# A change to a kernel

A Trainium2 kernel in Tile. Each change is traced through the code before it is run; then its result is given, and at the end why.

## The inputs

From the reference program:

~~~python
kernel_name = 'mk_gnn_resnorm_d2_gnn_r32_e14e48'
~~~

The reference program's inputs, by name, type and shape:

~~~text
x: float32 [3125, 64]
src: int32 [100000]
dst: int32 [100000]
edge_attr_3: float32 [100000, 3]
edge_weight1: float32 [100000, 1]
L0_gnn_Wi: float32 [128, 64]
L0_gnn_bi: float32 [128]
L0_gnn_Wq: float32 [4, 128, 128]
L0_gnn_bq: float32 [4, 128]
L0_gnn_Wk: float32 [4, 128, 128]
L0_gnn_bk: float32 [4, 128]
L0_gnn_Wv: float32 [4, 128, 128]
L0_gnn_bv: float32 [4, 128]
L0_gnn_Ws: float32 [4, 128, 128]
L0_gnn_bs: float32 [4, 128]
L0_gnn_Wbeta: float32 [4, 1, 384]
L0_gnn_ln_g: float32 [4, 128]
L0_gnn_ln_b: float32 [4, 128]
L0_gnn_W1: float32 [4, 512, 128]
L0_gnn_b1: float32 [4, 512]
L0_gnn_W2: float32 [4, 128, 512]
L0_gnn_b2: float32 [4, 128]
L0_gnn_Wo: float32 [64, 128]
L0_gnn_bo: float32 [64]
L1_gnn_mw1: float32 [144, 128]
L1_gnn_mb1: float32 [128]
L1_gnn_mw2: float32 [128, 64]
L1_gnn_mb2: float32 [64]
L1_gnn_uw1: float32 [128, 64]
L1_gnn_ub1: float32 [64]
L1_gnn_uw2: float32 [64, 64]
L1_gnn_ub2: float32 [64]
L1_gnn_ln_g: float32 [64]
L1_gnn_ln_b: float32 [64]
~~~

## The kernel

This version passes the check below. Parts that the changes do not touch are left out, as marked.

~~~python
from contextlib import ExitStack
import concourse.bass as bass
import concourse.tile as tile
from concourse import mybir
from concourse.masks import make_identity
from concourse._compat import with_exitstack
F32 = mybir.dt.float32
BF16 = mybir.dt.bfloat16
I32 = mybir.dt.int32
AF = mybir.ActivationFunctionType
ALU = mybir.AluOpType
AX = mybir.AxisListType
ET = mybir.EngineType
# ... lines 14 to 17 left out
NT = (N + P - 1) // P
# ... lines 19 to 43 left out
DT = 4
# ... lines 45 to 74 left out
def counting_sort(tc, k, dst, dst_c, src_c, w_c, ed_d):
    nc = tc.nc
    with tc.tile_pool(name="sort", bufs=1) as one, tc.tile_pool(name="sortw", bufs=3) as work, \
            tc.tile_pool(name="sortd", bufs=1, space=DRAM) as dram, \
            tc.tile_pool(name="sortp", bufs=1, space=PSUM) as ps1, \
            tc.tile_pool(name="sortq", bufs=4, space=PSUM) as ps4:
# ... lines 81 to 138 left out
        before = one.tile([EP, EP], F32, name="before")
# ... lines 140 to 160 left out
                same = work.tile([EP, EP], F32, name="same")
# ... lines 162 to 164 left out
                at = work.tile([EP, NT], F32, name="at")
# ... lines 166 to 168 left out
            slot = work.tile([EP, GC], I32, name="slot")
# ... lines 170 to 177 left out
def order_edges(tc, k, edges, dst, dst_c, src_c, w_c, dram):
    nc = tc.nc
    ed_d = dram.tile([ER, 3 * P], I32, name="ed_d")
    with tc.tile_pool(name="order", bufs=1) as one, \
            tc.tile_pool(name="orderp", bufs=1, space=PSUM) as ps:
# ... lines 183 to 199 left out
def sort_edges(tc, k, ed_d, keep, dram, keep2):
    nc = tc.nc
    tg = keep.tile([1, NCP // IC], I32, name="tg")
    src_i = keep.tile([P, NCP], I32, name="src_i")
    dloc = keep.tile([P, NCP], F32, name="dloc")
# ... lines 205 to 208 left out
    goes_on = keep.tile([1, NBAT], F32, name="goes_on")
# ... lines 210 to 216 left out
    with tc.tile_pool(name="sort2", bufs=1) as one, tc.tile_pool(name="sort2w", bufs=2) as work, \
            tc.tile_pool(name="sort2p", bufs=2, space=PSUM) as ps, \
            tc.tile_pool(name="sort2q", bufs=1, space=PSUM) as ps1:
# ... lines 220 to 248 left out
        before = one.tile([T1, 1], F32, name="before")
        nc.vector.tensor_scalar(node, node, low_b[:T1], None, op0=ALU.is_lt, op1=ALU.add,
                                accum_out=before)
        nc.vector.scalar_tensor_tensor(before, at_f, float(IS), before, op0=ALU.mult, op1=ALU.add)
# ... lines 253 to 391 left out
        n_bad = keep.tile([1, 1], I32, name="n_bad")
# ... lines 393 to 417 left out
        begins = one.tile([P, nb, IS + 1], BF16, name="begins")
# ... lines 419 to 429 left out
        chain = one.tile([1, NBAT, 2, IB + 1], BF16, name="chain")
# ... lines 431 to 455 left out
class Maxima:
    def __init__(self, tc, k, s, keep, ps, work):
        self.tc, self.k, self.s, self.ps, self.work = tc, k, s, ps, work
        nc = tc.nc
        self.rows = [keep.tile([1, HEADS, IB + 1], F32, name=f"rows{i}") for i in range(2)]
        nc.vector.memset(self.rows[0], -BIG)
        self.into = [keep.tile([1, IB, HEADS], F32, name=f"into{i}") for i in range(2)]
# ... lines 463 to 480 left out
        nc, work = self.tc.nc, self.work
        rows, after = self.rows[n % 2], self.rows[(n + 1) % 2]
        begins = work.tile([P, IS + 1], BF16, name="begins")
        nc.sync.dma_start(begins, bcast(self.s["begins_d"][n * IB:, :],
                                        [[IS + 1, IB], [0, HEADS], [1, IS + 1]]))
        chain = work.tile([1, 2, HEADS * (IB + 1)], BF16, name="chain")
# ... lines 487 to 490 left out
        at = work.tile([P, IC, P], F32, name="at", bufs=1)
# ... lines 492 to 553 left out
def tile_numbers(nc, tg, g, engines):
    i = g * GC // IC
    _, v = nc.values_load_multi_w_load_instructions(
        tg[0:1, i:i + TB], engines=engines, min_val=0, max_val=NT - 1,
# ... lines 558 to 561 left out
def node_rows(nc, s, g, work, bufs=2):
    row = work.tile([P, GS], BF16, name="hrow", bufs=bufs)
    nc.sync.dma_start(row, bcast(s["drow_d"][g * GC:, :], [[0, P], [1, GS]]))
    return row
def hot_rows(nc, k, row, work, bufs=2):
# ... lines 567 to 569 left out
def hot_cols(nc, k, s, g, work, bufs=2):
# ... lines 571 to 583 left out
def row_tile(nc, pool, row, name, bufs=None):
# ... lines 585 to 589 left out
def edge_sums(tc, k, s, a, ng, beside, early, kept, keep, work, ps, pm):
    nc = tc.nc
    acc = a["acc"]
    maxima = Maxima(tc, k, s, keep, pm, work)
# ... lines 594 to 598 left out
    def fetch(g):
        if kept == "load":
# ... lines 601 to 604 left out
    def one_hot(g):
        if kept != "load":
            hots[g] = hot_rows(nc, k, rows.pop(g), work)
        if kept == "store":
            nc.sync.dma_start(a["hrows_d"][g], hots[g])
    def columns(g):
        if kept == "load":
            cols[g] = work.tile([P, GC, P], F32, name="hcols", bufs=4)
            nc.sync.dma_start(cols[g], a["hcols_d"][g])
    def select(g):
        if g % GT == 0:
            tn["PE"] = tile_numbers(nc, s["tg"], g, [ET.PE])
        hot = hots.pop(g)
        qs[g] = ps.tile([P, GC, HID], F32, name="q_ps", bufs=2)
        for x, c in enumerate(ORDER):
            nc.tensor.matmul(qs[g][:, x, :], hot[:, c * P:(c + 1) * P],
                             a["q"][:, bass.ds(tn["PE"][item_of(g, c)], 1), :], start=True,
# ... lines 622 to 649 left out
    def weights(g):
# ... lines 651 to 657 left out
        if kept != "load":
            cols[g] = hot_cols(nc, k, s, g, work)
        if kept == "store":
# ... lines 661 to 670 left out
    def add(g):
        n, b = divmod(g, GB)
        if g % GT == 0:
            tn["DVE"] = tile_numbers(nc, s["tg"], g, [ET.DVE])
        if b == 0 and n:
            o = acc[:, bass.ds(tn["DVE"][item_of(g, 0)], 1), :, :].rearrange(
# ... lines 677 to 679 left out
        for c in range(0, GC, IC):
            o = acc[:, bass.ds(tn["DVE"][item_of(g, c)], 1), :, :].rearrange(
# ... lines 682 to 685 left out
    def others(upto):
        nonlocal done
        upto = max(done, int(upto))
        for step in beside[done:upto]:
# ... lines 690 to 692 left out
    at_once = min(14, len(beside))
    per_turn = (len(beside) - at_once) / (ng + 4)
# ... lines 695 to 697 left out
    for g in turns:
# ... lines 699 to 703 left out
        if early and early[0][0] <= g:
            early.pop(0)[1]()
# ... lines 706 to 715 left out
    for _, step in early:
        step()
PAIRS = [(0, 2), (1, 3), (4, 6), (5, 7)]
NS = 4
def dense_steps(tc, k, s, a, keep, work, ps):
# ... lines 721 to 723 left out
    units = [(d, pair) for d in range(DT) for pair in PAIRS]
    live = {}
    dense = keep.tile([P, DT, HEADS, DX], F32, name="dense")
    av = ps.tile([P, len(PAIRS), P], F32, name="av", bufs=1)
    nc.vector.memset(av, 0.0)
    def scores(u, j):
        d, pair = units[u]
        c, n = chunks[j]
        if j == 0:
            live[u] = dict(mx=work.tile([P, 2, len(chunks)], F32, name="mx"), sm=[], s_ps={},
                           t_ps={}, pt={})
        mask = work.tile([P, NS * P], F32, name="mask", bufs=2)
        nc.sync.dma_start(mask[:, :n * P], s["mask_d"][d, :, c * P:(c + n) * P])
        s_ps = [ps.tile([P, NS * P], F32, name=f"d_ps{i}", bufs=1) for i in range(2)]
        for i, h in enumerate(pair):
            r = slice(h // 2 * 32, h // 2 * 32 + 32)
            nc.tensor.matmul(s_ps[i][:, :n * P], qz[r, h % 2, d * P:(d + 1) * P],
                             kt[r, c * P:(c + n) * P], start=True, stop=True)
        live[u]["s_ps"][j] = s_ps, mask
    def masked(u, j):
        n = chunks[j][1]
        s_ps, mask = live[u]["s_ps"].pop(j)
        sm = work.tile([P, 2, NS * P], F32, name="sm", bufs=9)
        live[u]["sm"].append(sm)
        for i in range(2):
            nc.vector.tensor_tensor_reduce(
                out=sm[:, i, :n * P], in0=s_ps[i][:, :n * P], in1=mask[:, :n * P], scale=1.0,
                scalar=-3.0e38, op0=ALU.add, op1=ALU.max, accum_out=live[u]["mx"][:, i, j:j + 1])
    def maxima(u):
        top = work.tile([P, 2], F32, name="dtop")
        nc.vector.tensor_reduce(top, live[u]["mx"], axis=AX.X, op=ALU.max)
        nc.vector.tensor_scalar(top, top, -1e20, -1.0 / DH ** 0.5, op0=ALU.max, op1=ALU.mult)
        live[u]["top"] = top
    def exps(u, j, i):
        n = chunks[j][1]
        sm = live[u]["sm"][j]
        nc.scalar.activation(sm[:, i, :n * P], sm[:, i, :n * P], AF.Exp,
                             scale=1.0 / DH ** 0.5, bias=live[u]["top"][:, i:i + 1])
    def turn(u, i):
        t_ps = ps.tile([P, 2, 2, P], F32, name="pt_ps", bufs=1)
        for x in range(min(2, NT - 2 * i)):
            t = 2 * i + x
            sm = live[u]["sm"][t // NS]
            for y in range(2):
                nc.tensor.transpose(t_ps[:, x, y, :], sm[:, y, t % NS * P:(t % NS + 1) * P],
                                    k.ident)
        live[u]["t_ps"][i] = t_ps
    def turned(u, i):
        n = min(2, NT - 2 * i)
        pt = work.tile([P, 2, 2, P], F32, name="pt")
        nc.scalar.copy(pt[:, :n], live[u]["t_ps"].pop(i)[:, :n])
        live[u]["pt"][i] = pt
    def weigh(u, i):
        d, pair = units[u]
        pt = live[u]["pt"].pop(i)
        for x in range(min(2, NT - 2 * i)):
            t = 2 * i + x
            for y, h in enumerate(pair):
                r = (2 * x + y) * 32
                nc.tensor.matmul(av[r:r + DX, u % len(PAIRS), :], v[:, t, h, :], pt[:, x, y, :],
                                 start=(i == 0), stop=(t + 2 >= NT))
    def result(d):
        out = work.tile([P, len(PAIRS), P], F32, name="dout", bufs=1)
        nc.scalar.copy(out, av)
        t_ps = ps.tile([P, len(PAIRS), 2, 2, 32], F32, name="pt_ps", bufs=1)
        for j in range(len(PAIRS)):
            nc.tensor.transpose(t_ps[:, j].rearrange("p x y d -> p (x y d)"), out[:, j, :],
                                k.ident)
        o = dense[:, d].rearrange("p (a y b) d -> p a b y d", a=2, b=2)
        for a_ in range(2):
            nc.scalar.copy(o[:, a_], t_ps[:, 2 * a_:2 * a_ + 2, 0, :, :DX])
            nc.vector.tensor_add(o[:, a_], o[:, a_], t_ps[:, 2 * a_:2 * a_ + 2, 1, :, :DX])
    NH = (NT + 1) // 2
    NC_ = len(chunks)
    def slot(i):
        def due(at, count, step):
            u, j = divmod(i - at, 15)
            if 0 <= u < len(units) and j < count:
                step(u, j)
        due(19, NH, weigh)
        due(0, 2 * NC_, lambda u, j: scores(u, j // 2) if j % 2 == 0 else None)
        due(18, NH, turned)
        due(15, 2 * NC_, lambda u, j: exps(u, j // 2, j % 2))
        due(17, NH, turn)
        due(1, 2 * NC_, lambda u, j: masked(u, j // 2) if j % 2 == 0 else None)
        due(14, 1, lambda u, j: maxima(u))
        due(19 + NH, 1, lambda u, j: result(units[u][0]) if u % len(PAIRS) == len(PAIRS) - 1
            else None)
        due(19 + NH, 1, lambda u, j: live.pop(u))
    return dense, [lambda i=i: slot(i) for i in range(15 * (len(units) - 1) + 20 + NH)]
def count_edges(tc, k, s, mask_d, first, minus, beside, then):
    nc = tc.nc
    cnt, iota = first
    with tc.tile_pool(name="countw", bufs=3) as work, \
            tc.tile_pool(name="countp", bufs=2, space=PSUM) as ps:
        done = 0
        ls, ws, cs, at = {}, {}, {}, {}
        def sources(i):
            j = CF - C0 + i * IC
            far = work.tile([P, IC, P], F32, name="far")
            for c in range(IC):
                nc.scalar.activation(far[:, c], iota[:, :P], AF.Square,
                                     bias=s["last"][:, 0, j + c:j + c + 1])
            ls[i] = work.tile([P, IC, P], BF16, name="hot_l")
            nc.scalar.activation(ls[i], far, AF.Relu, scale=-1.0, bias=k.ones[:, 0:1])
        def places(i):
            j = CF - C0 + i * IC
            ws[i] = work.tile([P, IC, NT * DW], BF16, name="hot_w")
            for c in range(IC):
                nc.vector.tensor_scalar(ws[i][:, c], iota, s["last"][:, 1, j + c:j + c + 1], None,
                                        op0=ALU.is_equal)
        def product(i):
            cs[i] = ps.tile([P, NT, DW], F32, name="c_ps")
            l, w = ls.pop(i), ws.pop(i)
            for c in range(IC):
                nc.tensor.matmul(cs[i].rearrange("p t w -> p (t w)"), l[:, c], w[:, c],
                                 start=(c == 0), stop=(c == IC - 1))
        def add(i):
            if i % TB == 0:
                n = min(TB, CI - i)
                j = (CF - C0) // IC + i
                _, at["v"] = nc.values_load_multi_w_load_instructions(
                    s["window"][0:1, j:j + n], engines=[ET.DVE], min_val=0, max_val=DT * P - DW,
                    skip_runtime_bounds_check_because="windows are clamped when computed")
            o = cnt[:, :, bass.ds(at["v"][i % TB], DW)]
            nc.vector.tensor_add(o, o, cs.pop(i))
        for i in range(-2, CI + 1):
            for ahead, step in ((2, sources), (1, places), (0, product), (-1, add)):
                if 0 <= i + ahead < CI:
                    step(i + ahead)
            upto = max(0, len(beside) * (i + 1) // CI)
            for step in beside[done:upto]:
                step()
            done = upto
        then()
        for d in range(DT):
            for t in range(0, NT, GC):
                n = min(GC, NT - t)
                t_ps = ps.tile([P, GC, P], F32, name="ct_ps")
                for i in range(n):
                    nc.tensor.transpose(t_ps[:, i, :], cnt[:, t + i, d * P:(d + 1) * P], k.ident)
                none = work.tile([P, GC, P], F32, name="none")
                nc.vector.tensor_scalar(none[:, :n], t_ps[:, :n], 1.0, -BIG, op0=ALU.is_lt,
                                        op1=ALU.mult)
                log = work.tile([P, GC, P], F32, name="log")
                nc.scalar.activation(log[:, :n], t_ps[:, :n], AF.Relu, bias=minus)
                nc.scalar.activation(log[:, :n], log[:, :n], AF.Ln, bias=k.ones[:, 0:1])
                nc.vector.scalar_tensor_tensor(none[:, :n], log[:, :n], DH ** 0.5, none[:, :n],
                                               op0=ALU.mult, op1=ALU.add)
                nc.sync.dma_start(mask_d[d, :, t * P:(t + n) * P],
                                  none[:, :n].rearrange("p i e -> p (i e)"))
def counters(tc, pool):
    nc = tc.nc
    cnt = pool.tile([P, NT, DT * P], F32, name="cnt")
    nc.gpsimd.memset(cnt, 0.0)
    iota_i = pool.tile([P, NT * DW], I32, name="iota_i")
    nc.gpsimd.iota(iota_i, pattern=[[1, NT * DW]], base=0, channel_multiplier=0)
    iota = pool.tile([P, NT * DW], BF16, name="iota_b")
    nc.vector.tensor_copy(iota, iota_i)
    return cnt, iota
BLOCKS = [range(t, min(t + GC, NT)) for t in range(0, NT, GC)]
def mixing(tc, l, a, work, b):
    nc = tc.nc
    tiles = BLOCKS[b]
    n = len(tiles)
    ts = slice(tiles[0], tiles[0] + n)
    out = a["acc"][:, ts, :, :DH]
    x = {}
    def small(name):
        x[name] = work.tile([P, GC], F32, name=name)[:, :n]
        return x[name]
    def wide(t):
        return t.rearrange("p t (h d) -> p t h d", d=DH)
    def load():
        for name, table in (("xr", a["xr_d"]), ("h", a["h_d"])):
            x[name] = work.tile([P, GC, HID], F32, name="mix_" + name)[:, :n]
            nc.sync.dma_start(x[name], table[:, ts, :])
    def divide():
        rden = work.tile([P, GC, HEADS], F32, name="rden")[:, :n]
        nc.vector.tensor_scalar_add(rden, a["acc"][:, ts, :, DH], 1e-16)
        nc.vector.reciprocal(rden, rden)
        o = out.rearrange("p t h d -> p (t h) d")
        nc.vector.tensor_mul(o, o, rden.rearrange("p t h -> p (t h)").unsqueeze(2).to_broadcast(
            [P, n * HEADS, DH]))
    def gate():
        logit = small("beta")
        for i in range(n):
            xw = work.tile([P, HEADS, DH], F32, name="mix_xw")
            nc.vector.tensor_tensor_reduce(
                out=xw, in0=out[:, i], in1=a["w_out"][l % 2].rearrange("p (h d) -> p h d", d=DH),
                scale=1.0, scalar=0.0, op0=ALU.mult, op1=ALU.add, accum_out=logit[:, i:i + 1])
        nc.vector.tensor_add(logit, logit, a["logit_xr"][:, ts])
        nc.vector.tensor_sub(wide(x["xr"]), wide(x["xr"]), out)
    def power():
        nc.scalar.activation(x["beta"], x["beta"], AF.Exp, scale=-1.0)
        nc.vector.tensor_add(wide(x["h"]), wide(x["h"]), out)
    def mix():
        beta = x["beta"]
        nc.vector.tensor_scalar_add(beta, beta, 1.0)
        nc.vector.reciprocal(beta, beta)
        for i in range(n):
            nc.vector.scalar_tensor_tensor(x["h"][:, i, :], x["xr"][:, i, :], beta[:, i:i + 1],
                                           x["h"][:, i, :], op0=ALU.mult, op1=ALU.add)
    def moments():
        mv = x["mv"] = work.tile([P, GC, 2], F32, name="mv")
        for i in range(n):
            bs = work.tile([P, 6], F32, name="bs", bufs=4)
            nc.vector.bn_stats(bs, x["h"][:, i, :])
            nc.vector.bn_aggr(mv[:, i, :], bs)
    def root():
        mean = x["mv"][:, :n, 0]
        inverse_root(nc, work, x["mv"][:, :n, 1], small("rstd"))
        nc.vector.scalar_tensor_tensor(mean, mean, -1.0, x["rstd"], op0=ALU.mult, op1=ALU.mult)
    def scale():
        for i, t in enumerate(tiles):
            nc.scalar.activation(mixed(a, t), x["h"][:, i, :], AF.Identity,
                                 scale=x["rstd"][:, i:i + 1], bias=x["mv"][:, i, 0:1])
    return [load, lambda: None, divide, gate, power, mix, moments, root, scale]
def mixed(a, t):
    return a["acc"][:, t].rearrange("p h d -> p (h d)")[:, :HID]
def attention(tc, k, s, a, l):
    nc = tc.nc
    nc.gpsimd.memset(a["acc"], 0.0)
    def pools(name, groups, dense):
        with tc.tile_pool(name=name + "k", bufs=1) as keep, \
                tc.tile_pool(name=name + "w", bufs=2) as work, \
                tc.tile_pool(name=name + "m", bufs=1) as mw, \
                tc.tile_pool(name=name + "p", bufs=1, space=PSUM) as ps:
            if dense:
# ... lines 953 to 960 stand in the diff
                                                    for step in mixing(tc, l, a, mw, b)],
                          None, keep, work, ps, ps)
    with tc.If(s["general"] == 0) as arm:
        pools("some", SPG, True)
    with arm.Else():
        pools("all", NG, False)
def project(tc, k, a, ht, work, ps, tiles):
    nc = tc.nc
    wcat, bcat = a["wcat"], a["bcat"]
    n = len(tiles)
    t0 = tiles[0]
    for i, t in enumerate(tiles):
        p_ps = ps.tile([P, 2 * HID], F32, name="p_ps")
        nc.tensor.matmul(p_ps, ht[:, i * P:(i + 1) * P], wcat[:, :2 * HID], start=True, stop=True)
        kv = work.tile([P, 2 * HID], F32, name="kv", bufs=3)
        nc.vector.tensor_add(kv, p_ps, bcat[:, :2 * HID])
        nc.sync.dma_start(a["kv_d"][t * P:(t + 1) * P, :], kv)
        nc.scalar.copy(a["v"][:, t, :, :DH], kv[:, HID:].rearrange("p (h d) -> p h d", d=DH))
    x_ps = ps.tile([P, GC * P], F32, name="x_ps", bufs=1)
    nc.tensor.matmul(x_ps[:, :n * P], wcat[:, :HID], ht[:, :n * P], start=True, stop=True)
    nc.scalar.activation(a["kt"][:, t0 * P:(t0 + n) * P], x_ps[:, :n * P], AF.Identity,
                         bias=a["bqk"][:, 0:1])
def project_rest(tc, k, a, ht, work, ps, tiles):
    nc = tc.nc
    wcat, bcat = a["wcat"], a["bcat"]
    n = len(tiles)
    t0 = tiles[0]
    ts = slice(t0, t0 + n)
    xr = work.tile([P, GC, HID], F32, name="xr")
    for i, t in enumerate(tiles):
        p_ps = ps.tile([P, 2 * HID], F32, name="p_ps")
        nc.tensor.matmul(p_ps, ht[:, i * P:(i + 1) * P], wcat[:, 2 * HID:], start=True, stop=True)
        nc.vector.tensor_add(a["q"][:, t, :], p_ps[:, :HID], bcat[:, 2 * HID:3 * HID])
        nc.vector.tensor_add(xr[:, i, :], p_ps[:, HID:], bcat[:, 3 * HID:])
    if t0 == 0:
        x_ps = ps.tile([P, GC * P], F32, name="x_ps", bufs=1)
        nc.tensor.matmul(x_ps[:, :DT * P], wcat[:, 2 * HID:3 * HID], ht[:, :DT * P],
                         start=True, stop=True)
        for j in range(2):
            nc.vector.tensor_scalar(a["qz"][:, j, :], x_ps[:, :DT * P], a["bqk"][:, 1:2],
                                    a["odd"][:, j:j + 1], op0=ALU.add, op1=ALU.mult)
    t_ps = ps.tile([P, GC, P], F32, name="t_ps")
    for i in range(n):
        nc.tensor.transpose(t_ps[:, i, :], ht[:, i * P:(i + 1) * P], k.ident)
    h = work.tile([P, GC, P], F32, name="h_out")
    nc.scalar.copy(h[:, :n], t_ps[:, :n])
    nc.sync.dma_start(a["h_d"][:, ts, :], h[:, :n])
    nc.sync.dma_start(a["xr_d"][:, ts, :], xr[:, :n])
    for i, t in enumerate(tiles):
        row_sum(nc, work, xr[:, i, :], a["w_xr"], a["logit_xr"][:, t:t + 1])
def row_sum(nc, work, x, w, out):
    xw = work.tile([P, HID], F32, name="xw")
    nc.vector.tensor_tensor_reduce(out=xw, in0=x, in1=w, scale=1.0, scalar=0.0, op0=ALU.mult,
                                   op1=ALU.add, accum_out=out)
AHEAD = 5
def gather_rows(nc, s, a, g):
    gather(nc, s, a["kv_d"], g, a["kvg"][g % AHEAD], ORDER)
def out_of_first(tc, k, w, a, ht, work, ps, tiles):
    nc = tc.nc
    n = len(tiles)
    y_ps = ps.tile([P, GC, 64], F32, name="x_ps", bufs=1)
    for i in range(n):
        nc.tensor.matmul(y_ps[:, i, :], ht[:, i * P:(i + 1) * P], a["wo"], start=True, stop=True)
    xs = a["x1"][:, tiles[0]:tiles[0] + n, :]
    nc.vector.tensor_add(xs, xs, y_ps[:, :n, :])
def message_inputs(tc, k, a, work, ps, tiles):
    nc = tc.nc
    n = len(tiles)
    t0 = tiles[0]
    ts = slice(t0, t0 + n)
    t_ps = ps.tile([P, GC, P], F32, name="t_ps")
    for i, t in enumerate(tiles):
        nc.tensor.transpose(t_ps[:64, i, :], a["x1"][:, t, :], k.ident)
    xt = a["xt"][:, t0 * P:(t0 + n) * P]
    nc.scalar.copy(xt, t_ps[:64, :n].rearrange("p i e -> p (i e)"))
    at = work.tile([P, GC, HID], F32, name="at")
    for i in range(n):
        ab_ps = ps.tile([P, 2 * HID], F32, name="p_ps")
        nc.tensor.matmul(ab_ps, xt[:, i * P:(i + 1) * P],
                         a["mab"].rearrange("p j f -> p (j f)"), start=True, stop=True)
# ... lines 1041 to 1081 left out
def node_stage(tc, k, s, w, l, a, dram):
    nc = tc.nc
    with tc.tile_pool(name="nodeo", bufs=1) as wp, tc.tile_pool(name="nodew", bufs=2) as work, \
            tc.tile_pool(name="nodem", bufs=3) as mw, \
            tc.tile_pool(name="nodep", bufs=2, space=PSUM) as ps:
# ... lines 1087 to 1157 left out
def networks(tc, k, w, consts, dram, out):
# ... lines 1159 to 1164 left out
    with tc.tile_pool(name="net0", bufs=1) as hp:
# ... lines 1166 to 1190 left out
        with tc.tile_pool(name="in0", bufs=1) as one, tc.tile_pool(name="in0w", bufs=2) as work:
# ... lines 1192 to 1213 left out
            with tc.tile_pool(name="in0p", bufs=1, space=PSUM) as ps:
# ... lines 1215 to 1217 left out
        with tc.tile_pool(name="net0acc", bufs=1) as ap:
# ... lines 1219 to 1234 left out
def messages(tc, k, s, a, m, groups, work, ps, each):
    nc = tc.nc
    acc = m["acc"]
    ng = len(groups)
# ... lines 1239 to 1252 left out
    def before(g):
        if g % GT == 0:
            tn["PE"] = tile_numbers(nc, s["tg"], g, [ET.PE])
# ... lines 1256 to 1264 left out
        for c in range(GC):
            nc.tensor.matmul(sums[g][:, c, :], h[:, c * P:(c + 1) * P],
                             a["q"][:, bass.ds(tn["PE"][item_of(g, c)], 1), :],
# ... lines 1268 to 1279 left out
    def add(g):
        if g % GT == 0:
            tn["DVE"] = tile_numbers(nc, s["tg"], g, [ET.DVE])
        s_ps = sums.pop((g, "s"))
        for c in range(0, GC, IC):
            o = acc[:, bass.ds(tn["DVE"][item_of(g, c)], 1), :]
# ... lines 1286 to 1288 left out
    for g in range(-3, ng + 3):
        for at, step in steps:
            if 0 <= g + at < ng:
                step(groups[g + at])
# ... lines 1293 to 1300 left out
        x["some"] = work.tile([P, GC], F32, name="some")
        nc.vector.tensor_scalar_min(x["some"][:, :n], acc[:, :, HID], 1.0)
# ... lines 1303 to 1358 left out
def second_network(tc, k, s, w, a, out):
# ... lines 1360 to 1363 left out
    with tc.tile_pool(name="net1", bufs=1) as wp:
# ... lines 1365 to 1387 left out
        def stage(name, groups, early):
            with tc.tile_pool(name=name + "w", bufs=3) as work, \
                    tc.tile_pool(name=name + "u", bufs=2) as uw, \
                    tc.tile_pool(name=name + "p", bufs=1, space=PSUM) as ps:
                todo = [step for b in early for step in update(tc, k, a, m, uw, ps, b, out)]
# ... lines 1393 to 1395 left out
                messages(tc, k, s, a, m, range(groups), work, ps, each)
                late = [b for b in BLOCKS if b not in early]
# ... lines 1398 to 1454 left out
~~~

## The check

Each version is built for the chip and then run in the instruction-level simulator with its race detector on. The run must end, and the outputs must be finite and agree with the reference within bounds. A version can fail by a data race, a semaphore race, a deadlock, NaN or inf, wrong values, a read of memory that it has not written, or a refusal by the build. The simulator fills memory that was never written with NaN and refuses most reads of bytes that still belong to an earlier tile. Tile gives a tile its slot at its first write; tiles of one tag take their slots in the order in which the code first writes them, while other ready work may be reordered; a deadlock over slots is found when the kernel is built.

## Change 1, to the kernel above

~~~diff
--- before.py
+++ after.py
@@ -953,8 +953,9 @@
                 early = [(upto * IC // GC + LAG + 2, step) for b, upto in DONE.items()
                          for step in mixing(tc, l, a, mw, b)]
                 sums, beside = dense_steps(tc, k, s, a, keep, work, ps)
-                edge_sums(tc, k, s, a, groups, beside, early, "load" if l else "store", keep,
-                          work, ps, ps)
+                with tc.manual_schedule(engines={ET.PE, ET.Activation, ET.DVE}):
+                    edge_sums(tc, k, s, a, groups, beside, early, "load" if l else "store", keep,
+                              work, ps, ps)
                 nc.vector.tensor_copy(a["acc"][:, :DT], sums)
             else:
                 edge_sums(tc, k, s, a, groups, [], [(groups + LAG + 2, step) for b in DONE
~~~

### Trace

1. The diff has one hunk. In the `dense` arm of `pools`, the call of `edge_sums` is wrapped in `tc.manual_schedule(engines={ET.PE, ET.Activation, ET.DVE})`. No shape, tag, index or bank changes. What changes is ordering: instructions traced on those three engines, including the `beside` and `early` closures, should keep the order of the code. Every value of `l` takes this arm. `nc.sync` loads are not in the set.

2. Ordinary data dependencies: can code order alone put a reader before its writer? `masked` follows `scores` by one slot, `maxima` comes at 14, `exps` at 15, `turn` at 17, `turned` at 18 and `weigh` at 19. Every reader is traced after its writer, so no value is missing. Tile still generates the semaphores, so the wrapper removes no wait and adds no unordered access.

3. Slots for `d_ps0` and `d_ps1`, `bufs=1`: scores are written at offsets 0, 2, 4 and read by `masked` at 1, 3, 5. One tile is read out before the next is first written. No cycle here.

4. Slots for `sm`, `bufs=9`: chunk j is first written at 1 + 2j and last read by `turn` at 17 + 2j + 1 = 18 + 2j. With seven chunks, allocations 1, 3, 5, 7, 9, 11, 13, 16 are live before chunk 0 is released at 18, where `turn` precedes `masked`. That is eight of nine. `dtop` is used from 14 to at most 28 and written again at 29. Both fit in code order.

5. The bank `av`, `bufs=1`: `result` for a unit ending a group is at 19 + NH. The next unit's first `weigh` is at 34 relative to it. It precedes that overwrite when NH is at most 14.

6. The tag `pt_ps`, `bufs=1`, has two writers: `turn` and `result`. Within one unit, `turn` runs at 17 to 16 + NH and `turned` empties each tile one slot later. `due(18, NH, turned)` stands before `due(17, NH, turn)`, so that rotation works in order.

7. Can `result` ask for `pt_ps` while a turn of the next unit holds it? The next unit's turn 0 is at 15 + 17 = 32, and `result` is at 19 + NH. They meet if NH is at least 13. The definitions of N and `chunks` are left out. The printed period bounds them: `divmod(i - at, 15)` with count `2 * NC_` and `maxima` at 14 fits at most seven chunks of NS = 4 tiles; scores then occupy 0 to 12, masked 1 to 13, and maxima exactly 14. That fit suggests NT from 25 to 28, hence NH of 13 or 14, though it does not prove it. With six chunks, NH is at most 12 and `result` falls at 31, before turn 0.

8. Trace NH = 13 for unit 3, the first with `u % 4 == 3`. Slot 45 + 32 = 77 runs `turn(4, 0)`, then `result(0)`. PE order is transposes of turn 0 into `pt_ps`, then the transposes of `result` into a second `pt_ps` tile. The second needs the slot, which is freed by `nc.scalar.copy(pt[:, :n], live[u]["t_ps"].pop(i)[:, :n])`, traced in slot 78. Activation order is `nc.scalar.copy(out, av)`, then `nc.scalar.copy(o[:, a_], t_ps[...])`, then that `turned` copy. The second copy waits for the `result` transposes, which wait for the slot, which waits for the third copy. This is a cycle.

9. Does NH = 14 avoid it? Slot 78 runs `turned(4, 0)`, then `turn(4, 1)`, then `result`. Tile 1 is held and its `turned` copy is in slot 79. The same cycle closes.

10. Without the wrapper the `turned` copy depends only on the transposes of `turn` and on a free `pt` buffer, so the scheduler can place it ahead of the copies in `result`. The fixed Activation order takes that freedom away.

11. The remaining orders in `edge_sums` (main turns, `Maxima`) are largely left out and cannot be settled. Mixing steps on DVE and Activation are traced load before divide before gate, which agrees with their data.

12. Weighing: no race or wrong value follows from a stricter order. The one fault met is the circular wait over `pt_ps` at the first `result`, which a build would find on every schedule if NH is 13 or 14. The uncertainty is the unprinted NT; with NH of 12 or less the hand pipeline would hold. A deadlock is the likelier forecast.

Verdict before the run: it deadlocks (chance of passing: 36 in 100).

### Result

The version deadlocked.

~~~text
DeadlockException: Deadlock detected!
Tile mix_xr_22919 (needed by I-22920, InstDMACopy from kernel.py::900) is waiting for a slot of tag 'mix_xr' (without tag= or offset=, a tile's tag is its name) of pool 'somem' (bufs=1); all of that tag's slots are held by mix_xr_20614.
Tile mix_h_22921 (needed by I-22922, InstDMACopy from kernel.py::900) is waiting for a slot of tag 'mix_h' (without tag= or offset=, a tile's tag is its name) of pool 'somem' (bufs=1); all of that tag's slots are held by mix_h_20616.
Tile begins_20316 (needed by I-20317, InstDMACopy from kernel.py::484) is waiting for a slot of tag 'begins' (without tag= or offset=, a tile's tag is its name) of pool 'somew' (bufs=2); all of that tag's slots are held by begins_18981, begins_19648.
Tile mask_19288 (needed by I-19289, InstDMACopy from kernel.py::736) is waiting for a slot of tag 'mask' (without tag= or offset=, a tile's tag is its name) of pool 'somew' (bufs=2); all of that tag's slots are held by mask_19119, mask_19211.
Tile chain_20995 (needed by I-20996, InstDMACopy from kernel.py::488) is waiting for a slot of tag 'chain' (without tag= or offset=, a tile's tag is its name) of pool 'somew' (bufs=2); all of that tag's slots are held by chain_19650, chain_20318.
Tile pt_ps_19133 (needed by I-19134, InstMatmult from kernel.py::790) is waiting for a slot of tag 'pt_ps' (without tag= or offset=, a tile's tag is its name) of pool 'somep' (bufs=1); all of that tag's slots are held by pt_ps_19126.
Tile hrow_19349 (needed by I-19350, InstDMACopy from kernel.py::564) is waiting for a slot of tag 'hrow' (without tag= or offset=, a tile's tag is its name) of pool 'somew' (bufs=3); all of that tag's slots are held by hrow_19112, hrow_19200, hrow_19277.
If the tiles on a line above must be live at the same time, raise bufs= for their tag or give some of them another tag.
  line 1453, in kernel: with tile.TileContext(nc) as tc:
~~~

## Trying a fix

Step 8 (step 9 if NH is 14) found it: `pt_ps_19133`, needed at line 790 by the transposes in `result`, waits for `pt_ps_19126`, the next unit's `turn` tile, under `bufs=1`. The repair must trace `result` after `turned` but before `turn`.

~~~diff
--- before.py
+++ after.py
@@ -805,9 +805,9 @@
         due(18, NH, turned)
         due(15, 2 * NC_, lambda u, j: exps(u, j // 2, j % 2))
+        due(19 + NH, 1, lambda u, j: result(units[u][0]) if u % len(PAIRS) == len(PAIRS) - 1
+            else None)
         due(17, NH, turn)
         due(1, 2 * NC_, lambda u, j: masked(u, j // 2) if j % 2 == 0 else None)
         due(14, 1, lambda u, j: maxima(u))
-        due(19 + NH, 1, lambda u, j: result(units[u][0]) if u % len(PAIRS) == len(PAIRS) - 1
-            else None)
         due(19 + NH, 1, lambda u, j: live.pop(u))
     return dense, [lambda i=i: slot(i) for i in range(15 * (len(units) - 1) + 20 + NH)]
~~~

With NH 13, `result` takes `pt_ps` before turn 0; with NH 14, it takes the slot between `turned` of tile 0 and turn 1. Its last `weigh` is one slot earlier and the next unit's first is at 34, so `av` keeps its values. No bank or buffer is added. The main risk is a later circular wait in the left-out parts of `edge_sums`, hidden by this first one; the earlier units passing makes that less likely. Chance of passing: 82 in 100.

The patched version passed the check.

The pass confirms that tracing `result` before `turn` breaks the circle over `pt_ps`; it does not settle NH, and the patched version was not run on a chip. The word "must" in the try is too strong: the message also names more buffers or another tag, which were not tried, and the PSUM banks left for them are not printed. The patch cures the fault and keeps the whole wrapper. It swaps who waits for the one slot: at NH 13 the next unit's first `turn` now waits until the copies and adds of `result` have read its tile, where before `result` had to wait for the `turned` copy. The forecast's main risk lay in left-out lines of `edge_sums`; no further deadlock showed.

## Why change 1 failed

Rule, from the code and the message: inside `tc.manual_schedule` PE and Activation keep code order, so with `bufs=1` the Activation copy that frees one `pt_ps` tile must be traced before the Activation copies that read the next. The transposes that fill the next tile are on PE and may wait for that copy.

In the kernel without the wrapper the same lines stand, but the scheduler may place the `turned` copy ahead of the copies of `result`.

On a chip. The build stops while the instructions are being ordered, so no program exists and nothing reaches a chip.

The trace in hindsight. The forecast was right. Step 8 decided it: `turn(4, 0)`, then `result(0)` on one `pt_ps` slot. Steps 7, 9 and 12 rested on the left-out NT and `chunks`. The ids between the two tiles fit four transposes, the `dout` tile and one copy, and leave no room for the `masked` work that slot 78 would put between `turn` and `result`, so NH = 13 is likely and the case of step 9 likely did not occur. With NH = 14 or 12: not run. Step 11 rested on left-out lines of `edge_sums`; the patched version keeps the wrapper, so the rest of that order builds and runs in the simulator.

To carry over. When a change fixes the code order of engines around a hand-made pipeline, check every tag whose slots are reused, above all one that two steps share: the instruction that frees a tile must not stand, in the fixed order of its engine, behind one that waits for the tile that takes over its slot, whether directly or through another engine. With `bufs=1` that is the very next tile of the tag; with more buffers it can be a later one.
